# A change to a kernel

A Trainium2 kernel in raw Bass for eight cores. Each change is traced through the code before it is run; then its result is given, and at the end why.

## The inputs

From the reference program:

~~~python
kernel_name = 'mk_hybrid_d1_jaxref_1024_9b8712'
~~~

The reference program's inputs, by name, type and shape, before any split over the cores:

~~~text
L0_attn_a_x: float32 [8, 2048, 1024]
L0_attn_a_Wk: float32 [1024, 1024]
L0_attn_a_Wv: float32 [1024, 1024]
L0_attn_a_Wo: float32 [1024, 1024]
L0_attn_a_gate: float32 [16, 2]
L0_attn_a_freqs: float32 [16, 64]
L0_attn_b_Wq: float32 [1024, 1024]
L0_attn_b_bq: float32 [1024]
L0_attn_b_Wk: float32 [1024, 1024]
L0_attn_b_bk: float32 [1024]
L0_attn_b_Wv: float32 [1024, 1024]
L0_attn_b_bv: float32 [1024]
L0_attn_b_Wo: float32 [1024, 1024]
L0_attn_b_bo: float32 [1024]
L0_ffn_weight: float32 [1024, 1024]
~~~

## The kernel

This version passes the check below. Parts that the changes do not touch are left out, as marked.

~~~python
import contextlib
import numpy as np
import ml_dtypes
import concourse.bass as bass
import concourse.mybir as mybir
import concourse.bass_utils as bass_utils
F32 = mybir.dt.float32
BF16 = mybir.dt.bfloat16
AF = mybir.ActivationFunctionType
ALU = mybir.AluOpType
T = 2048
D = 1024
NCH = 4
NB = 8
NP = 13
NU = 320
PH = 10.0
TPI = float(2 * np.pi)
MAGIC = 12582912.0
def n_tr1(k, t):
    return k * 4 + t if k < 2 else 8 + (k - 2) * 12 + 8 + t
def n_tr2(j, t):
    return 8 + j * 12 + t
def n_tr3(j, t):
    return 12 + j * 12 + t
def n_sq1(k, t):
    return 2 * t if k == 1 else 16 + (k - 2) * 16 + 2 * t
def n_sq2(j, t):
    return 8 + j * 16 + t
def n_sq3(j, t):
    return 12 + j * 16 + t
def steps(i):
    return NP * i - 2 * min(i, 8)
def unit(n):
    c = 0
    while n >= 32 * (c + 1):
        n -= 32 * (c + 1)
        c += 1
    p, i = n // (4 * c + 4), n % (4 * c + 4)
    return c, p, (4 * c + i if i < 4 else i - 4), i
def unit_end(pc):
    c, p = pc // 8, pc % 8
    return 16 * c * (c + 1) + (p + 1) * (4 * c + 4)
def pair_done(g):
    if g < 0 or g >= NU // 2:
        return None
    c, p, _, i = unit(2 * g + 1)
    return c * 8 + p if i == 4 * c + 3 else None
NE = 128
TR_AT = (0, 1, 4, 7)
ROWS_AT = (2, 5, 8, 10)
def e_wob(c, t, h):
    return 48 + c * 20 + 2 * t + h
def e_tr(q):
    return (8 + 12 * (q // 4) if q < 8 else 56 + ((q - 8) // 4) * 20) + TR_AT[q % 4]
def e_ffn(c, t, h):
    return 56 + c * 20 + ROWS_AT[t] + h
def e_mix(r):
    if r in TR_AT:
        return TR_AT.index(r), None
    t = max(t for t in range(4) if ROWS_AT[t] <= r)
    return t, r - ROWS_AT[t]
# ... lines 63 to 85 left out
def e_halves(g):
    if g >= NU // 2:
        return []
    c, p, _, i = unit(2 * g)
    pc = c * 8 + p
    base = sum(sum(e_pair(q)) for q in range(pc)) + sum(e_pair(pc)[:i // 2])
    return list(range(base, base + e_pair(pc)[i // 2]))
def e_at(g):
    return [n // 2 for n in e_halves(g) if n % 2 == 1]
RING_SEQ = [("wo", 0), ("ff", 0), ("vv", 0), ("q", 0),
# ... lines 96 to 98 left out
NCAST = 6
def ring_of(stage, j):
    return RING_SEQ.index((stage, j))
def build_program():
    nc = bass.Bass("TRN2", target_bir_lowering=False)
    def din(name, shape, dt=F32):
        return nc.dram_tensor(name, shape, dt, kind="ExternalInput").ap()
    def dtmp(name, shape, dt=BF16):
        return nc.dram_tensor(name, shape, dt, kind="Internal").ap()
# ... lines 108 to 114 left out
    y_d = nc.dram_tensor("y", [T, D], F32, kind="ExternalOutput").ap()
# ... lines 116 to 120 left out
    with contextlib.ExitStack() as stack:
        e = stack.enter_context
        X = e(nc.sbuf_tensor("X", [128, 8 * D], F32))
        RING = e(nc.sbuf_tensor("RING", [128, 3 * 8192], BF16))
        XNS = e(nc.sbuf_tensor("XNS", [128, 8192], BF16))
        LNB = e(nc.sbuf_tensor("LNB", [128, 2048], BF16))
        AT = e(nc.sbuf_tensor("AT", [128, 4096], BF16))
        BVO = e(nc.sbuf_tensor("BVO", [128, D], F32))
        R = e(nc.sbuf_tensor("R", [128, 48144], BF16))
        IDENTB = e(nc.sbuf_tensor("IDENTB", [128, 128], BF16))
        VECS = e(nc.sbuf_tensor("VECS", [128, 56], F32))
        FB = e(nc.sbuf_tensor("FB", [128, 8], F32))
        CNT = e(nc.sbuf_tensor("CNT", [128, 4], F32))
        LAST = e(nc.sbuf_tensor("LAST", [128, 16], BF16))
        CAR = e(nc.sbuf_tensor("CAR", [128, 32], F32))
        CARP = e(nc.sbuf_tensor("CARP", [128, 16], F32))
        CTMP = e(nc.sbuf_tensor("CTMP", [128, 32], F32))
        R512 = e(nc.sbuf_tensor("R512", [128, 40], F32))
        S1 = e(nc.sbuf_tensor("S1", [128, 24], F32))
        S2 = e(nc.sbuf_tensor("S2", [128, 12], F32))
        LM = e(nc.sbuf_tensor("LM", [128, 12], F32))
        LR = e(nc.sbuf_tensor("LR", [128, 12], F32))
        LT = e(nc.sbuf_tensor("LT", [128, 4], F32))
        BST = e(nc.sbuf_tensor("BST", [128, 12], F32))
        MV4 = e(nc.sbuf_tensor("MV4", [128, 8], F32))
        RS4 = e(nc.sbuf_tensor("RS4", [128, 4], F32))
        NHALF = e(nc.sbuf_tensor("NHALF", [128, 2], F32))
        at = [0]
        def cut(n):
            at[0] += n
            return R[:, at[0] - n:at[0]]
        WK, WV = cut(8192), cut(8192)
        XN1 = (cut(4096), cut(4096))
        ROT = cut(8192)
        SC2 = (cut(1032), cut(1032))
        V012 = (cut(1024), cut(1024))
        Q4, S4 = cut(2048), cut(2048)
        FR = cut(1024).bitcast(F32)
        VST = cut(2 * 1536)
        QKST = cut(2048)
        JUNK = cut(1024)
        assert at[0] <= 48144
        FR1 = JUNK.bitcast(F32)
        XN2 = (XNS[:, 0:4096], XNS[:, 4096:8192])
        TROW = QKST[:, 0:1024].bitcast(F32)
        FROT = RING[:, 16384:24576].bitcast(F32)
        WSTAGE = RING[:, 0:16384].bitcast(F32)
        ROTU, ROTN = AT[:, 2048:3072].bitcast(F32), AT[:, 3072:4096].bitcast(F32)
        at[0] = 0
        QS = cut(4096)
        KV = [cut(10240), cut(10240), cut(10240), cut(10240)]
        assert at[0] <= 47120 - 2048
        PB, XN = XN2
        KT = [kv[:, 0:4096] for kv in KV]
        VS = [kv[:, 4096:10240] for kv in KV]
        OC, LD, RC = X[:, 0:1024], X[:, 1024:1536], X[:, 1536:2048]
        OT2 = (X[:, 2048:4096].bitcast(BF16), AT)
        XD = RING[:, 8192:16384].bitcast(F32)
        PKV = e(nc.psum_tensor("PKV", [128, 1024], F32))
        PJA = e(nc.psum_tensor("PJA", [128, 1024], F32))
        PJB = e(nc.psum_tensor("PJB", [128, 1024], F32))
        PTR = e(nc.psum_tensor("PTR", [128, 1024], F32))
        PJ4 = (PJA[:, 0:512], PJA[:, 512:1024], PJB[:, 0:512], PJB[:, 512:1024])
        PE2 = (PTR[:, 0:512], PTR[:, 512:1024])
        PS2 = (PKV, PJA)
        PO2 = (PJB[:, 0:512], PJB[:, 512:1024])
        def sem(name):
            return e(nc.semaphore(name))
        d_c, d_bv, d_bo = sem("d_c"), sem("d_bv"), sem("d_bo")
        d_id = sem("d_id")
        d_wk, d_wv = (tuple(sem("d_w%s%d" % (n, i)) for i in range(4)) for n in "kv")
        d_ws = tuple(sem("d_ws%d" % i) for i in range(NCAST))
        d_wob = sem("d_wob")
        d_x = tuple(sem("d_x%d" % i) for i in range(8))
        d_r = tuple(sem("d_r%d" % i) for i in range(3))
        d_rc = tuple(sem("d_rc%d" % i) for i in range(NCAST))
        d_x2 = tuple(sem("d_xs%d" % i) for i in range(4))
        d_vs = (sem("d_vs0"), sem("d_vs1"))
        d_st = tuple(sem("d_st%d" % i) for i in range(4))
        d_kl = tuple(sem("d_kl%d" % i) for i in range(4))
        d_vl = tuple(sem("d_vl%d" % i) for i in range(4))
        d_q = tuple(sem("d_q%d" % i) for i in range(8))
        d_y = tuple(sem("d_y%d" % i) for i in range(4))
        d_xd = tuple(sem("d_xd%d" % i) for i in range(4))
        v_ini, v_fb, v_rt, v_rf, v_r5 = sem("v_ini"), sem("v_fb"), sem("v_rt"), sem("v_rf"), sem("v_r5")
        v_fr, v_p = sem("v_fr"), sem("v_p")
        v_wo, v_ff, v_vv = sem("v_wo"), sem("v_ff"), sem("v_vv")
        v_ap = (sem("v_ap1"), sem("v_ap2"), sem("v_ap3"), sem("v_ap4"))
        v_e, v_bs, v_mv, v_oc, v_nm = sem("v_e"), sem("v_bs"), sem("v_mv"), sem("v_oc"), sem("v_nm")
        a_rot, a_rab, a_wk, a_sg = sem("a_rot"), sem("a_rab"), sem("a_wk"), sem("a_sg")
        a_t, a_v, a_s, a_ab, a_c = sem("a_t"), sem("a_v"), sem("a_s"), sem("a_ab"), sem("a_c")
        a_sq, a_tr, a_q, a_k = sem("a_sq"), sem("a_tr"), sem("a_q"), sem("a_k")
        a_exp, a_nl, a_r = sem("a_exp"), sem("a_nl"), sem("a_r")
        t_kr, t_v, t_tr, t_ad = sem("t_kr"), sem("t_v"), sem("t_tr"), sem("t_ad")
        a_at = sem("a_at")
        t_wo, t_ff, t_vv, t_q, t_k = sem("t_wo"), sem("t_ff"), sem("t_vv"), sem("t_q"), sem("t_k")
# ... lines 217 to 219 left out
        p_own, p_car, p_one, p_bo, p_r4 = sem("p_own"), sem("p_car"), sem("p_one"), sem("p_bo"), sem("p_r4")
        def xt(k, t):
            o = (k % 2) * 4096 + t * 1024
            return X[:, o:o + 1024]
        def xd(i):
            return xt(3, i % 4) if i >= 12 else XD[:, (i % 4) * 1024:(i % 4) * 1024 + 1024]
        def ring(u):
            return RING[:, (u % 3) * 8192:(u % 3) * 8192 + 8192]
        WSRC = {"wo": woa_s, "ff": wsg_s, "vv": wvb_s, "q": wq_s, "k": wkb_s, "wob": wob_s,
                "out": wsg_s}
        W_USED = {"wo": t_wo, "ff": t_ff, "vv": t_vv, "q": t_q, "k": t_k}
        E_USED = {"wo": 8, "ff": 20, "vv": 32, "q": 40}
        CASTS = (0, 1, 2, 3, 5)
        def fills(u):
            return sum(1 for w in range(u % 3, u + 1, 3) if w not in CASTS)
        block = e(nc.Block())
        @block.sync
        def _(s):
            def load_x(k, t):
                s.dma_start(out=xt(k, t), in_=x_d[k * 512 + t * 128:k * 512 + t * 128 + 128, :]
                            ).then_inc(d_x[(k % 2) * 4 + t], 16)
            def keep_w(u):
                if u == 1:
                    s.wait_ge(a_sg, 8)
                else:
                    s.wait_ge(d_rc[u], 16)
                s.dma_start(out=WSRC[RING_SEQ[u][0]], in_=ring(u)).then_inc(d_ws[u], 16)
            def load_w(u):
                stage, j = RING_SEQ[u - 3]
                if j < 3:
                    s.wait_ge(W_USED[stage], j * 8 + 8)
                else:
                    s.wait_ge(t_e, E_USED[stage])
                if u - 3 in CASTS:
                    s.wait_ge(d_ws[u - 3], 16)
                stage = RING_SEQ[u][0]
                if stage == "wob":
                    s.wait_ge(d_wob, 16)
                elif u < 10:
                    s.wait_ge(d_ws[ring_of(stage, 0)], 16)
                s.dma_start(out=ring(u), in_=WSRC[stage]).then_inc(d_r[u % 3], 16)
            def store_qk(j, b):
                s.dma_start(out=(q_s if b < 8 else k_s)[j][:, (b % 8) * 512:(b % 8) * 512 + 512],
                            in_=QKST[:, (b % 4) * 512:(b % 4) * 512 + 512]
                            ).then_inc(d_st[b % 4], 16)
            def load_k(c):
                for i in range(4):
                    s.wait_ge(d_st[i], 64 * c + 64)
                s.dma_start(out=KT[c], in_=k_s[c]).then_inc(d_kl[c], 16)
            def load_v(c):
                s.wait_ge(d_vs[0], 32 * c + 32)
                s.wait_ge(d_vs[1], 32 * c + 32)
                s.dma_start(out=VS[c].rearrange("p (n c) -> p n c", c=1536),
                            in_=v_s[4 * c:4 * c + 4].rearrange("n p c -> p n c")
                            ).then_inc(d_vl[c], 16)
            def load_q(c, p):
                s.dma_start(out=QS[:, p * 512:p * 512 + 512],
                            in_=q_s[c][:, p * 512:p * 512 + 512]).then_inc(d_q[p], 16)
            s.dma_start(out=VECS[:], in_=vecs_d).then_inc(d_c, 16)
            s.dma_start(out=TROW, in_=trow_d).then_inc(d_c, 16)
            for t in range(4):
                load_x(0, t)
            s.dma_start(out=IDENTB[:], in_=identb_d).then_inc(d_id, 16)
            for h in range(4):
                if h > 0:
                    s.wait_ge(d_wv[h - 1], 16)
                s.dma_start(
                    out=WSTAGE.rearrange("p (g c) -> p g c", c=1024)[:, :, h * 256:h * 256 + 256],
                    in_=wk_d.rearrange("(g p) c -> p g c", p=128)[:, :, h * 256:h * 256 + 256]
                ).then_inc(d_wk[h], 16)
            for t in range(4):
                load_x(1, t)
            s.dma_start(out=BVO[:], in_=bv_d).then_inc(d_bv, 16)
            keep_w(0)
            keep_w(1)
            keep_w(2)
            def store_k(j, b):
                s.wait_ge(a_k, j * 8 + b + 1)
                store_qk(j, 8 + b)
            def early(i):
                if i == 0:
                    s.wait_ge(t_kr, 32)
                    s.wait_ge(t_v, 32)
                    load_k(0)
                elif i < 3:
                    for p in range(4 * i - 4, 4 * i):
                        load_q(0, p)
                elif i == 3:
                    load_v(0)
            for k in range(1, NCH):
                j = k - 1
                if k > 1:
                    load_w(5 * k - 3)
                    if k == 2:
                        keep_w(5)
                    for b in range(8):
                        store_k(k - 2, b)
                    load_w(5 * k - 2)
                for t in range(4):
                    s.wait_ge(v_ff, j * 8 + 2 * t + 2)
                    s.dma_start(out=x2_s[j * 512 + t * 128:j * 512 + t * 128 + 128, :],
                                in_=xt(j, t)).then_inc(d_x2[t], 16)
                if k == 1:
                    keep_w(3)
                load_w(5 * k - 1)
                if j < 2:
                    for t in range(4):
                        s.wait_ge(v_ap[2], j * 4 + t + 1)
                        s.wait_ge(d_x2[t], j * 16 + 16)
                        load_x(j + 2, t)
                for t in range(4):
                    if t == 2:
                        for i in range(4 if k == 3 else 0):
                            early(i)
                        if k > 1:
                            load_w(5 * k)
                    s.wait_ge(v_vv, j * 8 + 2 * t + 2)
                    s.dma_start(out=v_s[4 * j + t],
                                in_=VST[:, (t % 2) * 1536:(t % 2) * 1536 + 1536]
                                ).then_inc(d_vs[t % 2], 16)
                for b in range(8):
                    s.wait_ge(a_q, j * 8 + b + 1)
                    store_qk(j, b)
                load_w(5 * k + 1)
            for b in range(8):
                store_k(2, b)
            load_w(17)
            load_k(1)
            load_v(1)
            s.wait_ge(v_p, steps(32))
            load_k(2)
            load_v(2)
            def load_xd(i):
                s.dma_start(out=xd(i), in_=x2_s[i * 128:i * 128 + 128, :]).then_inc(d_xd[i % 4], 16)
            def piece(m):
                kind, t, h = e_kind(m)
                if m in (7, 19, 31, 39):
                    load_w((7, 19, 31, 39).index(m) + 18)
                if m == 31:
                    s.wait_ge(v_e, 32)
                    s.dma_start(out=BVO[:], in_=bo_d).then_inc(d_bo, 16)
                if kind == "q":
                    s.wait_ge(v_e, m + 1)
                    store_qk(3, t)
                if m == 47:
                    s.wait_ge(t_e, 48)
                    for t in range(4):
                        s.wait_ge(d_x2[t], 16)
                        load_xd(t)
                if kind == "out" and h == 1:
                    s.wait_ge(v_e, m + 1)
                    s.dma_start(out=y_d[t * 128:t * 128 + 128, :], in_=xd(t)
                                ).then_inc(d_y[t % 4], 16)
                    if t < 8:
                        s.wait_ge(d_y[t % 4], (t // 4) * 16 + 16)
                        s.wait_ge(d_x2[t % 4], (t // 4) * 16 + 32)
                        load_xd(t + 4)
            for g in range(NU // 2):
                for m in e_at(g):
                    piece(m)
                pc = pair_done(g)
                if pc is not None and pc < 24:
                    s.wait_ge(t_s, 2 * g + 2)
                    if pc == 16:
                        for i in range(4):
                            s.wait_ge(d_st[i], 192 + 32)
                    load_q(pc // 8 + 1, pc % 8)
            for m in range(NE - 20, NE):
                piece(m)
            for t in range(4):
                s.wait_ge(d_y[t], 64)
        @block.gpsimd
        def _(g):
            own = [0]
            def chained(ins):
                ins.then_inc(p_own, 1)
                own[0] += 1
                g.wait_ge(p_own, own[0])
            def cast_w(out, src, dsem):
                g.dma_start(out=out.rearrange("p (g c) -> p g c", c=1024),
                            in_=src.rearrange("(g p) c -> p g c", p=128)).then_inc(dsem, 16)
# ... lines 401 to 413 left out
            def root(q):
                i = q % 4
                g.wait_ge(v_mv, q + 1)
                chained(g.tensor_scalar(RS4[:, i:i + 1], MV4[:, 2 * i + 1:2 * i + 2], 1e-5,
                                        None, ALU.add))
                g.tensor_tensor(RS4[:, i:i + 1], RS4[:, i:i + 1], NHALF[:, 0:1], ALU.pow
                                ).then_inc(p_r4, 1)
            def turn(k):
                g.wait_ge(v_p, steps(k * 8 + 7) + 10)
                c4 = CAR[:].rearrange("p (b i) -> p b i", i=4)
                cp = CARP[:].rearrange("p (b i) -> p b i", i=2)
# ... lines 425 to 437 left out
            def cast_wv(h):
                g.dma_start(
                    out=WV.rearrange("p (g c) -> p g c", c=1024)[:, :, h * 256:h * 256 + 256],
                    in_=wv_d.rearrange("(g p) c -> p g c", p=128)[:, :, h * 256:h * 256 + 256]
                ).then_inc(d_wv[h], 16)
# ... lines 443 to 482 left out
            def mask(n):
                pb = PB[:, (n % 4) * 1024:(n % 4) * 1024 + 1024].rearrange(
                    "p (h q) -> p h q", h=2)[:, :, 0:128]
                g.wait_ge(a_exp, n + 1)
                g.affine_select(pb, pb, [[0, 2], [1, 128]], ALU.is_ge, 0.0, base=0,
                                channel_multiplier=-1).then_inc(p_sel, 1)
            def piece(m):
                kind, t, h = e_kind(m)
                if h == 1 and kind in ("wo", "ff", "wob"):
                    root({"wo": 4, "ff": 8, "wob": 12}[kind] + t)
                for i in range(4, 16):
                    if m == (e_ffn(i // 4 - 1, i % 4, 1) + 3 if i < 12 else e_wob(2, i - 12, 0)):
                        bo_add(i)
            first = ((1, 6, 4), (1, 6, 6), (1, 7, 2), (1, 7, 4))
            for q in range(NU // 2):
# ... lines 498 to 501 left out
                if q == 3:
                    g.wait_ge(v_p, steps(32))
                    g.wait_ge(a_sq, 48)
                    g.wait_ge(d_vs[0], 96)
# ... lines 506 to 515 left out
        def _(t_):
            def wide8(out, w, c0, src, part=range(8)):
                for i in part:
                    ins = t_.matmul(out, w[:, i * 1024 + c0:i * 1024 + c0 + 128],
                                    src[:, i * 512:i * 512 + 512], start=(i == 0), stop=(i == 7))
                return ins
            def rows8(out, src, t, w, h, part=range(8)):
                for i in part:
                    ins = t_.matmul(out, src[:, i * 512 + t * 128:i * 512 + t * 128 + 128],
                                    w[:, i * 1024 + h * 512:i * 1024 + h * 512 + 512],
                                    start=(i == 0), stop=(i == 7))
                return ins
            def turn8(out, t, part=range(8)):
                ob = out.bitcast(BF16)
                for i in part:
                    ins = t_.transpose(ob[:, i * 128:i * 128 + 128],
                                       LNB[:, (t % 2) * 1024 + i * 128:(t % 2) * 1024 + i * 128 + 128],
                                       IDENTB[:])
                return ins
            def kr(k, s):
                if s == 0:
                    t_.wait_ge(a_tr, n_tr1(k, 3) + 1)
                if k == 0 and s % 2 == 0:
                    t_.wait_ge(a_wk, s // 2 + 1)
                if k * 8 + s > 0:
                    t_.wait_ge(v_fr, k * 8 + s)
                wide8(PKV[:, 0:512], WK, s * 128, XN1[k % 2]).then_inc(t_kr, 1)
            def vp(k, s):
                if k == 0 and s % 2 == 0:
                    t_.wait_ge(d_wv[s // 2], 16)
                if k * 8 + s > 0:
                    t_.wait_ge(a_v, 2 * (k * 8 + s))
                wide8(PKV[:, 512:1024], WV, s * 128, XN1[k % 2]).then_inc(t_v, 1)
            def tr(n, i, k, t):
                t_.wait_ge(v_ap[n], k * 4 + t + 1)
                if i >= 2:
                    t_.wait_ge(a_tr, i - 1)
                elif i == 0:
                    t_.wait_ge(d_id, 16)
                turn8(PE2[i % 2], t).then_inc(t_tr, 1)
            def bank(stage, j, r):
                outs = {"wo": v_wo, "ff": v_ff, "vv": v_vv, "q": a_q, "k": a_k}
                if r >= 4:
                    t_.wait_ge(outs[stage], j * 8 + r - 3)
                elif stage == "wo" and j > 0:
                    t_.wait_ge(a_q, j * 8 - 3 + r)
                elif stage == "k":
                    last, m = ("wo", j + 1) if j < 2 else ("q", 2)
                    t_.wait_ge(outs[last], m * 8 + r + 5)
                elif stage == "ff":
                    last, m = ("k", j - 1) if j > 0 else ("wo", 0)
                    t_.wait_ge(outs[last], m * 8 + r + 5)
                elif stage != "wo":
                    t_.wait_ge(outs["ff" if stage == "vv" else "vv"], j * 8 + r + 5)
                return PJ4[r % 4]
            def weight(stage, j):
                u = ring_of(stage, j)
                if u in CASTS:
                    t_.wait_ge(d_rc[u], 16)
                else:
                    t_.wait_ge(d_r[u % 3], fills(u) * 16)
            def wo(j, t):
                if t == 0:
                    weight("wo", j)
                    if j == 0:
                        t_.wait_ge(a_at, 8)
                    else:
                        t_.wait_ge(v_p, steps(j * 8 + 8))
                for h in range(2):
                    rows8(bank("wo", j, 2 * t + h), AT, t, ring(ring_of("wo", j)), h
                          ).then_inc(t_wo, 1)
            def ff(j, t):
                if t == 0:
                    weight("ff", j)
                t_.wait_ge(a_tr, n_tr2(j, t) + 1)
                for h in range(2):
                    rows8(bank("ff", j, 2 * t + h), XN2[j % 2], t, ring(ring_of("ff", j)), h
                          ).then_inc(t_ff, 1)
            def vv(j, t):
                if t == 0:
                    weight("vv", j)
                t_.wait_ge(a_tr, n_tr3(j, t) + 1)
                for h in range(2):
                    rows8(bank("vv", j, 2 * t + h), XN2[j % 2], t, ring(ring_of("vv", j)), h
                          ).then_inc(t_vv, 1)
            def qk(stage, j, b):
                if b == 0:
                    weight(stage, j)
                wide8(bank(stage, j, b), ring(ring_of(stage, j)), b * 128, XN2[j % 2]
                      ).then_inc(t_q if stage == "q" else t_k, 1)
            def add(s):
                if s > 3:
                    t_.wait_ge(a_at, s - 3)
                for h in (1, 0):
                    t_.wait_ge(v_p, steps(s) + (9 if h else 11))
                    for i in range(2):
                        ins = t_.matmul(PJ4[s % 4], IDENTB[:],
                                        Q4[:, h * 1024 + i * 512:h * 1024 + i * 512 + 512],
                                        start=(h == 1 and i == 0), stop=(h == 0 and i == 1))
                    ins.then_inc(t_ad, 1)
            def turn_pair(n, k, t):
                for u in (t, t + 1):
                    tr(n, (n_tr1, n_tr2, n_tr3)[n](k, u), k, u)
            turn_pair(0, 0, 0)
            turn_pair(0, 0, 2)
            kr(0, 0)
            vp(0, 0)
            for k in range(NCH):
                j = k - 1
                for s in range(8):
                    if k > 0 and s == 0:
                        wo(j, 0)
                    if s < 7:
                        kr(k, s + 1)
                    if k > 0 and s == 0:
                        wo(j, 1)
                    if s < 7:
                        vp(k, s + 1)
                    if k == 0 and s > 0:
                        add(s - 1)
                    if k > 0:
                        if s == 0:
                            wo(j, 2)
                            wo(j, 3)
                        elif s == 1:
                            for b in range(4 if k > 1 else 0):
                                qk("k", j - 1, b)
                        elif s == 2:
                            turn_pair(1, j, 0)
                            for b in range(4, 8 if k > 1 else 4):
                                qk("k", j - 1, b)
                        elif s == 3:
                            turn_pair(1, j, 2)
                            ff(j, 0)
                            ff(j, 1)
                        elif s == 4:
                            ff(j, 2)
                            ff(j, 3)
                        elif s == 5:
# ... lines 655 to 667 left out
                    elif s == 7:
# ... lines 669 to 676 left out
                        if k < NCH - 1:
                            kr(k + 1, 0)
                            vp(k + 1, 0)
                        if k == 0:
# ... lines 681 to 686 left out
            def scores(n):
# ... lines 688 to 692 left out
                if i == 0:
                    t_.wait_ge(d_q[p], 16 * c + 16)
                    if p == 0 and c < 3:
                        t_.wait_ge(d_kl[c], 16)
                    elif p == 0:
                        t_.wait_ge(v_e, 48)
                if n >= 2:
                    t_.wait_ge(a_exp, n - 1)
                q0 = 128 * i if i < 4 else 0
                ps = PS2[n % 2]
                k0 = p * 512 + (kt % 4) * 128
                nq = 512 - q0
                for h in range(2):
                    r0 = h * 64
                    ins = t_.matmul(ps[:, h * 512:h * 512 + nq],
                                    KT[kt // 4][r0:r0 + 64, k0:k0 + 128],
                                    QS[r0:r0 + 64, p * 512 + q0:p * 512 + 512],
                                    start=True, stop=True, tile_position=(r0, 0))
                ins.then_inc(t_s, 1)
            def av(n):
                c, p, kt, i = unit(n)
                if i < 4:
                    t_.wait_ge(p_sel, 4 * (c * 8 + p) + i + 1)
                elif n >= NU - 2:
                    t_.wait_ge(a_exp, n + 1)
                if i == 0:
                    if c * 8 + p > 0:
                        t_.wait_ge(v_oc, 2 * (c * 8 + p))
                    if p == 0 and c < 3:
                        t_.wait_ge(d_vl[c], 16)
                q0 = 128 * i if i < 4 else 0
                nq = 512 - q0
                pb = PB[:, (n % 4) * 1024:(n % 4) * 1024 + 1024]
                va = (kt % 4) * 1536 + p * 192
                for h in range(2):
                    ins = t_.matmul(PO2[h][:, q0:512],
                                    VS[kt // 4][:, va + h * 64:va + h * 64 + 128],
                                    pb[:, h * 512:h * 512 + nq],
                                    start=(i == 0), stop=(i == 4 * c + 3))
                ins.then_inc(t_av, 1)
            def piece_waits(m):
# ... lines 734 to 740 left out
                elif m in (48, 58):
                    weight(kind, 0)
                if kind == "wo" and m == 0:
                    t_.wait_ge(v_p, steps(32))
                elif kind == "tr":
                    t_.wait_ge(v_ap[3], t + 1)
# ... lines 747 to 786 left out
        def _(v):
# ... lines 788 to 798 left out
            def rotor(b):
                if b > 0:
                    v.wait_ge(v_rf, b)
                v.tensor_scalar(ROTU, TROW, FB[:, b:b + 1], None, ALU.mult).then_inc(v_rt, 1)
                v.wait_ge(v_rt, 2 * b + 1)
                v.tensor_scalar(ROTN, ROTU, MAGIC, MAGIC, ALU.add, ALU.subtract
                                ).then_inc(v_rt, 1)
                v.wait_ge(v_rt, 2 * b + 2)
                v.tensor_sub(FROT[:, b * 512:b * 512 + 512], ROTN, ROTU).then_inc(v_rf, 1)
            def twice(ap, n):
                return bass.AP(ap.tensor, ap.offset, [list(ap.ap[0]), [0, 2], [1, n]])
            def frac(k, s):
                v.wait_ge(a_t, k * 8 + s + 1)
                fr = FR1 if (k, s) == (0, 1) else FR
                v.scalar_tensor_tensor(fr, fr, MAGIC, PKV[:, 0:512], ALU.subtract, ALU.subtract
                                       ).then_inc(v_fr, 1)
            q_ = Q4.rearrange("p (i t) -> p i t", i=4)
            z_ = S4.rearrange("p (i t) -> p i t", i=4)
            def sums(k, s):
# ... lines 818 to 823 left out
                def scan(c):
# ... lines 825 to 830 left out
                    v.tensor_tensor_scan(z_[:, c], q_[:, c], q_[:, c], ini, ALU.add, ALU.bypass
                                         ).then_inc(v_p, 1)
                if 0 < i < 9:
                    v.wait_ge(v_p, b)
                if k == 0:
                    v.memset(sc[:, :, 0], 0.0).then_inc(v_p, 1)
                else:
                    v.tensor_copy(sc[:, :, 0], last).then_inc(v_p, 1)
                v.wait_ge(a_v, 2 * i + 2)
                if k == 0:
                    v.wait_ge(a_rot, s + 2)
                if 0 < i < 9:
                    v.wait_ge(t_ad, 2 * i - 1)
                v.tensor_tensor(q_[:, 2:4], twice(v0, 512), rot, ALU.mult).then_inc(v_p, 1)
                v.wait_ge(v_p, b + 2)
                if k > 0:
                    v.wait_ge(p_car, k)
# ... lines 848 to 851 left out
                v.wait_ge(a_c, i + 1)
                v.tensor_copy(last, sc[:, :, 512]).then_inc(v_p, 1)
                if 0 < i < 9:
                    v.wait_ge(t_ad, 2 * i)
                v.tensor_tensor(q_[:, 0:2], twice(v1, 512), sc[:, :, 0:512], ALU.mult
                                ).then_inc(v_p, 1)
                v.wait_ge(v_p, b + 6)
                scan(0)
                scan(1)
            def turned_back(k, s):
# ... lines 862 to 864 left out
                rot = ROT[:, s * 1024:s * 1024 + 1024].rearrange("p (i t) -> p i t", i=2)
                v.tensor_tensor(q_[:, 2:4], z_[:, 2:4], rot, ALU.mult).then_inc(v_p, 1)
                v.wait_ge(v_p, b + 8)
                v.tensor_copy(CAR[:, 4 * s:4 * s + 4], z_[:, :, 511]).then_inc(v_p, 1)
                v.tensor_tensor(q_[:, 0:2], z_[:, 0:2], sc[:, :, 1:513], ALU.mult
                                ).then_inc(v_p, 1)
                if k > 0:
                    v.wait_ge(v_p, b + 11)
                    v.tensor_tensor(z_[:, 0:2], q_[:, 0:2], q_[:, 2:4], ALU.add).then_inc(v_p, 1)
            def close(k, s):
                if k == 0:
                    return
                v.wait_ge(v_p, steps(k * 8 + s) + 12)
                if k > 0:
                    v.wait_ge(t_wo, k * 8)
                v.tensor_tensor(AT[:, s * 512:s * 512 + 512], z_[:, 0], z_[:, 1], ALU.add
                                ).then_inc(v_p, 1)
            def apply(n, k, t):
                i = (n_tr1, n_tr2, n_tr3)[n](k, t)
# ... lines 884 to 899 left out
            def ff_res(j, t):
                for h in range(2):
                    x = xt(j, t)[:, h * 512:h * 512 + 512]
                    v.wait_ge(t_ff, j * 8 + 2 * t + h + 1)
                    v.scalar_tensor_tensor(x, PJ4[(2 * t + h) % 4], 1.0, x, ALU.mult, ALU.add,
                                           accum_out=S1[:, 16 + 2 * t + h:17 + 2 * t + h]
                                           ).then_inc(v_ff, 1)
# ... lines 907 to 927 left out
            def scaled(q, x, sem_):
                t = q % 4
                v.wait_ge(p_r4, q + 1)
                v.tensor_scalar(LNB[:, (t % 2) * 1024:(t % 2) * 1024 + 1024], x,
                                MV4[:, 2 * t:2 * t + 1], RS4[:, t:t + 1], ALU.subtract, ALU.mult
                                ).then_inc(sem_, 1)
# ... lines 934 to 984 left out
            def take(pc):
                v.wait_ge(t_av, unit_end(pc))
                if pc > 0:
                    v.wait_ge(v_nm, 2 * pc)
                else:
                    for t in range(4):
                        v.wait_ge(d_x2[t], 48)
                v.tensor_copy(OC[:, 0:512], PO2[0]).then_inc(v_oc, 1)
                v.tensor_copy(OC[:, 512:1024], PO2[1]).then_inc(v_oc, 1)
            def norm(pc):
                c, p = pc // 8, pc % 8
                v.wait_ge(a_r, pc + 1)
                if c >= 2 and p == 0:
                    v.wait_ge(t_e, e_wob(c - 2, 3, 1) + 1)
                elif c == 1 and p == 0:
                    v.wait_ge(t_e, 8)
                for h in range(2):
                    r = slice(h * 64, h * 64 + 64)
                    v.tensor_tensor(OT2[c % 2][r, p * 512:p * 512 + 512],
                                    OC[r, h * 512:h * 512 + 512], RC[r, :], ALU.mult
                                    ).then_inc(v_nm, 1)
            def apply4(q):
                v.wait_ge(t_tr if q < 2 else t_e, 40 if q < 2 else e_tr(q - 2) + 1)
                scaled(q + 4, xt(3, q % 4) if q < 8 else xd(q - 8), v_ap[3])
            def piece(m):
                kind, t, h = e_kind(m)
                src = PE2[m % 2]
                half = slice(h * 512, h * 512 + 512)
                if kind == "wob" and h == 0:
                    v.wait_ge(p_bo, t + 1)
                elif kind == "q":
                    v.wait_ge(d_st[t % 4], 192 + 16 * (t // 4))
                elif m == 20:
                    v.wait_ge(p_one, 3)
                v.wait_ge(t_e, m + 1)
                if kind == "tr":
                    v.tensor_copy(
                        XN.rearrange("p (g n) -> p g n", n=512)[
                            :, :, (t % 4) * 128:(t % 4) * 128 + 128],
                        src.bitcast(BF16).rearrange("p (g n) -> p g n", n=128)).then_inc(v_e, 1)
                    if not (t >= 6 and t % 4 >= 2):
                        apply4(t + 2)
                elif kind == "wo":
                    x = xt(3, t)[:, half]
                    v.scalar_tensor_tensor(x, src, VECS[:, 52 + t:53 + t], x, ALU.mult, ALU.add
                                           ).then_inc(v_e, 1)
                    v.wait_ge(v_e, m + 1)
                    gather(4 + t, x, h)
                    if h == 1 and t in (1, 2):
                        apply4(t - 1)
                elif kind == "ff":
                    x = xt(3, t)[:, half]
                    v.tensor_tensor(x, src, x, ALU.add).then_inc(v_e, 1)
                    v.wait_ge(v_e, m + 1)
                    gather(8 + t, x, h)
                elif kind == "vv":
                    o = VS[3][:, t * 1536 + h * 768:t * 1536 + h * 768 + 768]
                    v.tensor_tensor(
                        bass.AP(o.tensor, o.offset, [list(o.ap[0]), [192, 4], [128, 2], [1, 64]]),
                        src.rearrange("p (q i c) -> p q i c", i=2, c=64),
                        BVO[:, half].rearrange("p (q i c) -> p q i c", i=2, c=64),
                        ALU.add).then_inc(v_e, 1)
                elif kind == "q":
                    v.tensor_scalar(QKST[:, (t % 4) * 512:(t % 4) * 512 + 512], src,
                                    VECS[:, t:t + 1], None, ALU.add).then_inc(v_e, 1)
                elif kind == "k":
                    v.tensor_scalar(KT[3][:, t * 512:t * 512 + 512], src,
                                    VECS[:, 8 + t:9 + t], None, ALU.add).then_inc(v_e, 1)
                elif kind == "wob":
                    x = xd(t)[:, half]
                    v.tensor_tensor(x, src, x, ALU.add).then_inc(v_e, 1)
                    v.wait_ge(v_e, m + 1)
                    gather(12 + t, x, h)
                    if h == 1 and t % 4 in (1, 2):
                        apply4(8 + t - 1)
                else:
                    x = xd(t)[:, half]
                    v.tensor_tensor(x, src, x, ALU.add).then_inc(v_e, 1)
            for g in range(NU // 2 + 3):
                pc = pair_done(g - 3)
                if pc is not None:
                    norm(pc)
                for m in e_at(g):
                    piece(m)
                pc = pair_done(g - 1)
                if pc is not None:
                    take(pc)
            for m in range(NE - 20, NE):
                piece(m)
        @block.scalar
        def _(s_):
            def rotor(b, waved):
                f = FROT[:, b * 512:b * 512 + 512]
                o = b * 1024
                s_.wait_ge(v_rf, b + 1)
                s_.activation(ROT[:, o + 512:o + 1024], f, AF.Sin, scale=-TPI).then_inc(a_rab, 1)
                s_.wait_ge(a_rot, b + 1)
                if waved > 0:
                    s_.wait_ge(a_c, waved)
# ... lines 1084 to 1087 left out
            def junk(i):
                if i > 0:
                    s_.wait_ge(a_sq, i)
                return JUNK
# ... lines 1092 to 1098 left out
            def stat(n, j, t):
                i = (n_sq2 if n == 1 else n_sq3)(j, t)
                s_.wait_ge(v_wo if n == 1 else v_ff, j * 8 + 2 * t + 2)
                s_.activation(junk(i), xt(j, t), AF.Square,
                              accum_out=S2[:, n * 4 + t:n * 4 + t + 1]).then_inc(a_sq, 1)
            def turned(dst, i, t):
                s_.wait_ge(t_tr, i + 1)
                s_.activation(
                    dst.rearrange("p (g n) -> p g n", n=512)[:, :, t * 128:t * 128 + 128],
                    PE2[i % 2].bitcast(BF16).rearrange("p (g n) -> p g n", n=128), AF.Copy
                ).then_inc(a_tr, 1)
            def turned1(k, t):
                if k >= 2:
                    s_.wait_ge(t_v, (k - 1) * 8)
                turned(XN1[k % 2], n_tr1(k, t), t)
            def turned2(j, t):
                if j > 1:
                    s_.wait_ge(t_k, (j - 1) * 8)
                turned(XN2[j % 2], n_tr2(j, t), t)
            def turned3(j, t):
                s_.wait_ge(t_ff, j * 8 + 2 * t + 2)
                turned(XN2[j % 2], n_tr3(j, t), t)
            def wk_scale(h):
                s_.wait_ge(d_wk[h], 16)
                s_.activation(
                    WK.rearrange("p (g c) -> p g c", c=1024)[:, :, h * 256:h * 256 + 256],
                    WSTAGE.rearrange("p (g c) -> p g c", c=1024)[:, :, h * 256:h * 256 + 256],
                    AF.Copy, scale=PH / TPI).then_inc(a_wk, 1)
            def phase(k, s):
                i = k * 8 + s
                s_.wait_ge(t_kr, i + 1)
                if i > 1:
                    s_.wait_ge(a_c, i)
# ... lines 1132 to 1135 left out
            def waves(k, s):
                i = k * 8 + s
                sc = SC2[i % 2].rearrange("p (i t) -> p i t", i=2)
                s_.wait_ge(t_v, i + 1)
                if i >= 2:
                    s_.wait_ge(v_p, steps(i - 1))
                vb = V012[i % 2]
                s_.activation(vb[:, 0:512], PKV[:, 512:1024], AF.Copy,
# ... lines 1144 to 1154 left out
            def at_out(s):
                s_.wait_ge(t_ad, 2 * s + 2)
                s_.activation(AT[:, s * 512:s * 512 + 512], PJ4[s % 4], AF.Copy).then_inc(a_at, 1)
            def sign(i):
                if i == 0:
                    s_.wait_ge(d_rc[1], 16)
                w = ring(1)[:, i * 1024:i * 1024 + 1024]
                s_.activation(w, w, AF.Sign).then_inc(a_sg, 1)
            def qk_out(j, b):
                n = j * 4 + b // 4
                if n > 0:
                    s_.wait_ge(d_st[b % 4], n * 16)
                s_.wait_ge(t_q if b < 8 else t_k, j * 8 + b % 8 + 1)
                s_.activation(QKST[:, (b % 4) * 512:(b % 4) * 512 + 512], PJ4[b % 4],
                              AF.Identity, bias=VECS[:, b:b + 1]
                              ).then_inc(a_q if b < 8 else a_k, 1)
# ... lines 1171 to 1186 left out
            for k in range(NCH):
                j = k - 1
                for s in range(8):
                    if s < 7:
                        phase(k, s + 1)
                    if k == 0 and s == 0:
                        wk_scale(1)
                    if k > 0:
# ... lines 1195 to 1204 left out
                            wk_scale(s + 1)
                        if s > 0:
                            at_out(s - 1)
                        for b in ((1, 2), (3, 4), (5, 6), (7,), (), (), (), ())[s]:
                            rotor(b, s + 2)
                        if s in (4, 5):
                            stat1(1, 2 * s - 8)
                            stat1(1, 2 * s - 7)
                    else:
                        if s in (0, 1):
                            stat(1, j, 2 * s)
                            stat(1, j, 2 * s + 1)
                        elif s in (4, 5):
                            stat(2, j, 2 * s - 8)
                            stat(2, j, 2 * s - 7)
                        if k > 1 and s in (1, 2):
                            for b in range(4 * s - 4, 4 * s):
                                qk_out(j - 1, 8 + b)
                    if s == 6:
                        if 0 < k < NCH - 1:
                            for t in range(4):
                                stat1(k + 1, t)
                        if k < NCH - 1:
                            turned1(k + 1, 0)
                            turned1(k + 1, 1)
                        if k > 0:
                            qk_out(j, 0)
                            qk_out(j, 1)
                    elif s == 7:
                        if k > 0:
                            qk_out(j, 2)
                            qk_out(j, 3)
                        if k < NCH - 1:
                            turned1(k + 1, 2)
                            turned1(k + 1, 3)
                        if k > 0:
                            qk_out(j, 4)
                            qk_out(j, 5)
                        if k < NCH - 1:
                            phase(k + 1, 0)
                            waves(k + 1, 0)
                        if k > 0:
                            qk_out(j, 6)
                            qk_out(j, 7)
                    if k == 0 and s == 7:
                        at_out(7)
                        for i in range(8):
                            sign(i)
            for b in range(8):
                qk_out(2, 8 + b)
            def exps(n):
                i = unit(n)[3]
                s_.wait_ge(t_s, n + 1)
                if n >= 4:
                    s_.wait_ge(t_av, n - 3)
                ps, pb = PS2[n % 2], PB[:, (n % 4) * 1024:(n % 4) * 1024 + 1024]
                nq = 512 - (128 * i if i < 4 else 0)
                if nq == 512:
                    s_.activation(pb, ps[:], AF.Exp, scale=0.125).then_inc(a_exp, 1)
                else:
                    s_.activation(pb.rearrange("p (h q) -> p h q", h=2)[:, :, 0:nq],
                                  ps[:].rearrange("p (h q) -> p h q", h=2)[:, :, 0:nq],
                                  AF.Exp, scale=0.125).then_inc(a_exp, 1)
            def recip(pc):
                s_.wait_ge(v_oc, 2 * pc + 2)
                if pc > 0:
                    s_.wait_ge(a_r, pc)
                s_.activation(LD[0:64, :], OC[64:128, 0:512], AF.Ln).then_inc(a_nl, 1)
                s_.activation(LD[64:128, :], OC[0:64, 512:1024], AF.Ln).then_inc(a_nl, 1)
                s_.wait_ge(a_nl, 2 * pc + 2)
                if pc > 0:
                    s_.wait_ge(v_nm, 2 * pc)
                s_.activation(RC, LD, AF.Exp, scale=-1.0).then_inc(a_r, 1)
            for g in range(NU // 2 + 2):
                if g < NU // 2:
                    exps(2 * g)
                    exps(2 * g + 1)
                pc = pair_done(g - 2)
                if pc is not None:
                    recip(pc)
    return nc
def _prep_inputs(inputs):
    f32 = np.float32
    arr = lambda n: np.asarray(inputs[n], dtype=f32)
    x = arr("L0_attn_a_x")
    gate, freqs = arr("L0_attn_a_gate"), arr("L0_attn_a_freqs")
    flat = lambda a: np.ascontiguousarray(a)
    col = lambda a: np.ascontiguousarray(np.asarray(a).reshape(8, 128).T)
    shared = {
        "wk": flat(arr("L0_attn_a_Wk")), "wv": flat(arr("L0_attn_a_Wv")),
        "woa": flat(arr("L0_attn_a_Wo")), "wts": flat(arr("L0_ffn_weight").T),
        "wqT": flat(arr("L0_attn_b_Wq").T), "wkbT": flat(arr("L0_attn_b_Wk").T),
        "wvbT": flat(arr("L0_attn_b_Wv").T), "wobT": flat(arr("L0_attn_b_Wo").T),
# ... lines 1298 to 1303 left out
    ], axis=1).astype(f32)
    shared["trow"] = flat(np.broadcast_to(np.arange(512, dtype=f32)[None, :], (128, 512)))
    shared["bvb"] = flat(np.broadcast_to(arr("L0_attn_b_bv")[None, :], (128, D)))
    shared["bob"] = flat(np.broadcast_to(arr("L0_attn_b_bo")[None, :], (128, D)))
    shared["identb"] = np.ascontiguousarray(np.eye(128, dtype=ml_dtypes.bfloat16))
    in_maps = []
# ... lines 1310 to 1323 left out
~~~

## The check

Each version is built for the chip and then run in the instruction-level simulator with its race detector on. The run must end, and the outputs must be finite and agree with the reference within bounds. A version can fail by a data race, a semaphore race, a deadlock, NaN or inf, wrong values, a read of memory that it has not written, or a refusal by the build. The simulator fills memory that was never written with NaN and refuses most reads of bytes that still belong to an earlier tile.

## Change 1, to the kernel above

~~~diff
--- before.py
+++ after.py
@@ -166,13 +166,10 @@
         FROT = RING[:, 16384:24576].bitcast(F32)
         WSTAGE = RING[:, 0:16384].bitcast(F32)
         ROTU, ROTN = AT[:, 2048:3072].bitcast(F32), AT[:, 3072:4096].bitcast(F32)
-        at[0] = 0
-        QS = cut(4096)
-        KV = [cut(10240), cut(10240), cut(10240), cut(10240)]
-        assert at[0] <= 47120 - 2048
+        KT = (R[:, 0:4096], R[:, 10240:14336], R[:, 26624:30720], R[:, 36864:40960])
+        VS = (R[:, 4096:10240], R[:, 20480:26624], R[:, 30720:36864], R[:, 40960:47104])
+        QS = XN1[0]
         PB, XN = XN2
-        KT = [kv[:, 0:4096] for kv in KV]
-        VS = [kv[:, 4096:10240] for kv in KV]
         OC, LD, RC = X[:, 0:1024], X[:, 1024:1536], X[:, 1536:2048]
         OT2 = (X[:, 2048:4096].bitcast(BF16), AT)
         XD = RING[:, 8192:16384].bitcast(F32)
@@ -296,18 +293,15 @@
             def store_k(j, b):
                 s.wait_ge(a_k, j * 8 + b + 1)
                 store_qk(j, 8 + b)
-            def early(i):
-                if i == 0:
-                    s.wait_ge(t_kr, 32)
-                    s.wait_ge(t_v, 32)
-                    load_k(0)
-                elif i < 3:
-                    for p in range(4 * i - 4, 4 * i):
-                        load_q(0, p)
-                elif i == 3:
-                    load_v(0)
             for k in range(1, NCH):
                 j = k - 1
+                if k == 3:
+                    s.wait_ge(t_kr, 24)
+                    s.wait_ge(t_v, 24)
+                    for i in range(4):
+                        s.wait_ge(d_st[i], 64)
+                    for p in range(8):
+                        load_q(0, p)
                 if k > 1:
                     load_w(5 * k - 3)
                     if k == 2:
@@ -329,8 +323,10 @@
                         load_x(j + 2, t)
                 for t in range(4):
                     if t == 2:
-                        for i in range(4 if k == 3 else 0):
-                            early(i)
+                        if k == 3:
+                            s.wait_ge(t_kr, 32)
+                            s.wait_ge(t_v, 32)
+                            load_k(0)
                         if k > 1:
                             load_w(5 * k)
                     s.wait_ge(v_vv, j * 8 + 2 * t + 2)
@@ -340,11 +336,14 @@
                 for b in range(8):
                     s.wait_ge(a_q, j * 8 + b + 1)
                     store_qk(j, b)
+                    if k == 3 and b == 4:
+                        load_v(0)
                 load_w(5 * k + 1)
             for b in range(8):
                 store_k(2, b)
             load_w(17)
             load_k(1)
+            s.wait_ge(v_p, steps(26))
             load_v(1)
             s.wait_ge(v_p, steps(32))
             load_k(2)
@@ -587,6 +586,8 @@
             def ff(j, t):
                 if t == 0:
                     weight("ff", j)
+                    if j == 0:
+                        t_.wait_ge(a_sg, 8)
                 t_.wait_ge(a_tr, n_tr2(j, t) + 1)
                 for h in range(2):
                     rows8(bank("ff", j, 2 * t + h), XN2[j % 2], t, ring(ring_of("ff", j)), h
@@ -625,7 +626,7 @@
                 for s in range(8):
                     if k > 0 and s == 0:
                         wo(j, 0)
-                    if s < 7:
+                    if s < 7 and not (k > 0 and s == 1):
                         kr(k, s + 1)
                     if k > 0 and s == 0:
                         wo(j, 1)
@@ -636,6 +637,7 @@
                     if k > 0:
                         if s == 0:
                             wo(j, 2)
+                            kr(k, 2)
                             wo(j, 3)
                         elif s == 1:
                             for b in range(4 if k > 1 else 0):
@@ -1061,11 +1063,11 @@
                     x = xd(t)[:, half]
                     v.tensor_tensor(x, src, x, ALU.add).then_inc(v_e, 1)
             for g in range(NU // 2 + 3):
+                for m in e_at(g):
+                    piece(m)
                 pc = pair_done(g - 3)
                 if pc is not None:
                     norm(pc)
-                for m in e_at(g):
-                    piece(m)
                 pc = pair_done(g - 1)
                 if pc is not None:
                     take(pc)
@@ -1217,9 +1219,12 @@
                         elif s in (4, 5):
                             stat(2, j, 2 * s - 8)
                             stat(2, j, 2 * s - 7)
-                        if k > 1 and s in (1, 2):
+                        if s in (1, 2):
                             for b in range(4 * s - 4, 4 * s):
-                                qk_out(j - 1, 8 + b)
+                                if k > 1:
+                                    qk_out(j - 1, 8 + b)
+                                else:
+                                    sign(b)
                     if s == 6:
                         if 0 < k < NCH - 1:
                             for t in range(4):
@@ -1248,8 +1253,6 @@
                             qk_out(j, 7)
                     if k == 0 and s == 7:
                         at_out(7)
-                        for i in range(8):
-                            sign(i)
             for b in range(8):
                 qk_out(2, 8 + b)
             def exps(n):
@@ -1265,21 +1268,29 @@
                     s_.activation(pb.rearrange("p (h q) -> p h q", h=2)[:, :, 0:nq],
                                   ps[:].rearrange("p (h q) -> p h q", h=2)[:, :, 0:nq],
                                   AF.Exp, scale=0.125).then_inc(a_exp, 1)
+            def logs(pc, h):
+                s_.wait_ge(v_oc, 2 * pc + h + 1)
+                if pc > 0 and h == 0:
+                    s_.wait_ge(a_r, pc)
+                lo, hi = slice(0, 64), slice(64, 128)
+                s_.activation(LD[hi if h else lo, :],
+                              OC[lo if h else hi, h * 512:h * 512 + 512], AF.Ln).then_inc(a_nl, 1)
             def recip(pc):
-                s_.wait_ge(v_oc, 2 * pc + 2)
-                if pc > 0:
-                    s_.wait_ge(a_r, pc)
-                s_.activation(LD[0:64, :], OC[64:128, 0:512], AF.Ln).then_inc(a_nl, 1)
-                s_.activation(LD[64:128, :], OC[0:64, 512:1024], AF.Ln).then_inc(a_nl, 1)
                 s_.wait_ge(a_nl, 2 * pc + 2)
                 if pc > 0:
                     s_.wait_ge(v_nm, 2 * pc)
                 s_.activation(RC, LD, AF.Exp, scale=-1.0).then_inc(a_r, 1)
-            for g in range(NU // 2 + 2):
+            for g in range(NU // 2 + 3):
                 if g < NU // 2:
                     exps(2 * g)
+                pc = pair_done(g - 2)
+                if pc is not None:
+                    logs(pc, 0)
+                if g < NU // 2:
                     exps(2 * g + 1)
-                pc = pair_done(g - 2)
+                if pc is not None:
+                    logs(pc, 1)
+                pc = pair_done(g - 3)
                 if pc is not None:
                     recip(pc)
     return nc
~~~

### Trace

1. Hunks in order.
- Layout: `KT`, `VS` and `QS` become fixed slices of `R`; `QS` becomes `XN1[0]`, and the size assertion goes.
- Sync: `early` is removed. The chunk-0 q loads move to the top of k=3, `load_k(0)` stays at t==2, `load_v(0)` moves to b==4, and `load_v(1)` gains `v_p` >= steps(26).
- Tensor: `ff(0,0)` gains `a_sg` >= 8, and `kr(k,2)` moves between `wo(j,2)` and `wo(j,3)`.
- Vector: `e_at` pieces now run before `norm`.
- Scalar: `sign` moves to k=1, s=1,2.
- Scalar: `recip` splits into `logs` (g-2) and the Exp (g-3), and its loop grows by one.

2. The map of `R`, from the unchanged `cut` calls:
- WK 0:8192, WV 8192:16384.
- XN1[0] 16384:20480, XN1[1] 20480:24576.
- ROT 24576:32768, SC2 to 34832, V012 to 36880.
- Q4 to 38928, S4 to 40976, FR to 42000.
- VST 42000:45072, QKST 45072:47120, JUNK to 48144, which equals the asserted limit.

The old attention map ended at 4096 + 4*10240 = 45056, below QKST. The removed `assert at[0] <= 47120 - 2048` kept it at or below 45072.

The new map leaves 14336:16384 unused and puts VS[3] at 40960:47104. Columns 45072:47104 of VS[3] are therefore QKST columns. No new slice leaves `R`, so there is no out-of-bounds access.

3. Who still uses QKST while VS[3] is live? `qk_out(2, 8+b)` writes it on Scalar after the four chunks, and `store_k(2,b)` reads it by DMA. Later, Vector's "q" piece writes it: `v.tensor_scalar(QKST[:, (t % 4) * 512:...`, and `store_qk(3,t)` reads it. None of these uses moved away.

4. Who writes VS[3] in that range? The "vv" piece writes `VS[3][:, t * 1536 + h * 768: ...]`. For t=2 it covers 44032:45568, so its tail is in QKST. For t=3 it covers 45568:47104, entirely in QKST. The gap columns [64:128) of every 192 hold the ones used for the row sums. Vector's `p_one` >= 3 wait at m==20 points to their writer on GpSimd; that code is left out.

5. Order against the earlier stores. For the last four k blocks, b=12..15 in `qk_out`, n = 2*4+3 = 11, so Scalar waits for `d_st` >= 176 before writing. The DMA reading each of those blocks raises that semaphore to 192.

Sync first waits for 192 in `load_k(2)` (64*2+64). Vector waits for 192 only in the "q" piece. `E_USED` gives wo to 8, ff to 20, vv to 32 and q to 40, so vv is m below 32 and q is m=32..39. Vector's vv waits are `t_e` >= m+1 and `p_one` >= 3, with no `d_st`.

6. Could another wait imply `d_st` 192 before vv? Weight 17 for vv is issued by `load_w(17)`, before `load_k(1)` and `load_k(2)`, so it does not carry Sync's wait for 192; it does follow `store_k(2,...)` on Sync's queue, and what its own full count shows of those stores' reads is not traced here. `d_kl[0]` was issued inside k=3, before `store_k(2,...)`.

A chunk-1 `d_q` would imply it, because `load_q(1,p)` follows `load_k(2)` in Sync's order. Pieces from m=48 consume chunk 0's output, so vv work is expected around chunk 0, but `e_pair` is left out and the exact trip is not known.

GpSimd at q==3 visibly waits only for `v_p`, `a_sq` and `d_vs`. Those cover Q4/S4, JUNK and VST; `d_st` is absent from the printed lines. `a_exp` does order Scalar's own writes earlier, but not the DMA reads. The Trainium skill says DMA data has landed only once the full semaphore increment has arrived, so a store being issued does not free its source. Writes into VS[3]'s tail can race with the last k stores.

7. Even if that timing is harmless, the contents collide. Vector writes V for t=2,3 first, then the q pieces at m=32..39 overwrite all four 512-column QKST slots. At c=3, `av` reads `VS[kt // 4]` with `va = (kt % 4) * 1536 + p * 192`. For kt=15 every column is q data, and for kt=14 the columns from 1040 on are. V values and ones columns are both lost, so the last chunk would be wrong if the run got that far.

8. Remaining loads. QS overwrites XN1[0], whose last readers are k=2's `kr` and `vp`. `t_kr` and `t_v` >= 24 close that, and turned1(3) writes XN1[1]. The source q_s[0] is closed by `d_st` >= 64. KT[0], VS[0] and KT[1] overlay WK/WV after both reach 32.

VS[1] covers XN1[1] and ROT 24576:26624, the s=0,1 rotors. steps(26) covers k=3 units 24 and 25. KT[2] and VS[2] wait for steps(32).

9. `sign`: could Sync, stuck in `keep_w(1)` until `a_sg` 8, block it? Scalar reaches s=2 of k=1 needing `v_wo` and phase results; x for k=1 was already loaded and the "wo" weight comes by the GpSimd cast through `d_rc`. The new `ff` wait closes the read of signed weights. No cycle shows.

10. `kr(k,2)` waits for `v_fr` >= 8k+2, which comes from `frac(k,1)`. That needs `kr(k,1)`, earlier on Tensor. Vector's surrounding order is left out, so nothing is concluded beyond that dependence.

11. `logs`/`recip`: `logs(pc,0)` waits for `v_oc` 2pc+1 and the previous `a_r`; the Exp waits for both `a_nl`, and `norm` waits for `a_r`. `take` waits for the previous `v_nm`, so OC is safe. Moving pieces ahead of `norm` could matter only if a piece in the same trip needs that norm; `piece_waits` and `e_pair` are left out.

12. Weighing: the VS[3]/QKST overlap is certain from the printed offsets. It produces overwritten V at c=3, and earlier an unordered pair between the last k-store DMA reads and the VS[3] writes (ones or vv). The race comes first in time and the detector is on, so the forecast is a data race, with wrong values the second possibility.

Verdict before the run: it fails with a data race (chance of passing: 4 in 100).

### Result

The version failed with a data race.

~~~text
RaceCondition: Single-core race (core 0)
WRITE(R) without proper synchronization with prior op READ(R) that updates d_st0 to 192, but this WRITE only waited on d_st0 >= 176. The prior op is SDMA packets on HWDGE queue of SP (qSPDynamicHW) engines 0,1,2,3,4,5,6,7,8,9,10,11,12,13,14,15 (#119 on engine 0).
Prior Instruction I-292 :  SP DMACopy out=[dt.bfloat16@k_s_set+1050624:[[4096, 128], [1, 512]]] in=[dt.bfloat16@R_set+45072:[[48144, 128], [1, 512]]] queue=qSPDynamicHW mode=Copy oob_is_err=True cce_op=AluOpType.bypass single_packet=False ant_dge_precooked=True  update:S[d_st0]+=16
Current Instruction I-812 :  PL Memset out=[dt.bfloat16@R_set+41024:[[48144, 128], [192, 32], [1, 64]]] mode=Const constant=16256  update:S[p_one]++1
~~~

## Trying a fix

Steps 2 to 6 found this fault. `VS[3]` at 40960:47104 covers the first `QKST` slot at 45072, which I-292 reads while raising `d_st0` to 192. I-812 starts at 41024, its ones columns, ordered only after 176. Step 7 shows that a wait would not save V, so the slices must be disjoint.

~~~diff
--- before.py
+++ after.py
@@ -167,6 +167,6 @@
         WSTAGE = RING[:, 0:16384].bitcast(F32)
         ROTU, ROTN = AT[:, 2048:3072].bitcast(F32), AT[:, 3072:4096].bitcast(F32)
-        KT = (R[:, 0:4096], R[:, 10240:14336], R[:, 26624:30720], R[:, 36864:40960])
-        VS = (R[:, 4096:10240], R[:, 20480:26624], R[:, 30720:36864], R[:, 40960:47104])
+        KT = (R[:, 0:4096], R[:, 20480:24576], R[:, 24576:28672], R[:, 34816:38912])
+        VS = (R[:, 4096:10240], R[:, 10240:16384], R[:, 28672:34816], R[:, 38912:45056])
         QS = XN1[0]
         PB, XN = XN2
~~~

The slices tile 0:45056 around `QS` without overlap and end below `QKST`. `VS[1]` now fills the rest of WV and `KT[1]` fills `XN1[1]`, both free once `t_kr` and `t_v` reach 32. Chunks 2 and 3 return to the addresses of the passing version. The `steps(26)` wait stays and is harmless. The main risk is a hidden deadlock from moving pieces ahead of `norm` or from the later reciprocal, since the piece schedule is left out. Chance of passing: 82 in 100.

The patched version passed the check.

The run confirms that disjoint slices end the race and that no deadlock, race or wrong value hid behind it; the patched version was not run on a chip. The patch cures the fault and keeps the rest of the change. It leaves one line to mend: `s.wait_ge(v_p, steps(26))` before `load_v(1)` guarded the ROT columns 24576:26624, which `VS[1]` no longer covers, so that load waits for more than its slot needs.

## Why change 1 failed

The deciding rule comes from the message and the Trainium skill's page "DMA: Bandwidth & Descriptors": a wait for less than the store's full completion count does not free its source for an engine to write. Before the change, `assert at[0] <= 47120 - 2048` kept the map below `QKST`, so these writes needed no such wait.

A chip is harmed too: nothing orders the pair, and by plain arithmetic the later "q" pieces write 45072:47120, over the last columns of `VS[3]` (not run).

The trace in hindsight. Steps 2 to 6 decided it: the map of `R`, `VS[3]` reaching into `QKST`, and 176 held where 192 was needed. Step 12 allowed "ones or vv"; the message settles the ones memset on Pool. Step 6 rested partly on left-out GpSimd lines, and the result confirms that the memset did not have 192. Step 7's second fault, q data over V for kt=14 from column 1040 and all of kt=15, recounts correctly but was not run; the patched version does not have it, since `VS[3]` ends at 45056. The doubts over Vector's order around `frac`, `e_pair` and `piece_waits` in steps 10 and 11 sit in code the patched version keeps, and its simulator run found no fault there.

To carry over. When buffers that share one allocation are moved and a size assertion goes with them, add up the end of each new slice against every neighbour still in use, and for any overlap look for an order, direct or through other waits, after the neighbour's last use; where that use is a DMA store and an engine writes next, a wait for less than the store's full count does not give that order. Where both contents are needed at the same time, no wait will do: the slices have to be disjoint.
